# A change to a kernel

A Trainium2 kernel in raw Bass. Each change is traced through the code before it is run; then its result is given, and at the end why.

## The inputs

The reference program's inputs, by name, type and shape:

~~~text
L0_attn_x: float32 [32, 256, 128]
L0_attn_W_qkv: float32 [128, 384]
L0_attn_W_out: float32 [128, 128]
L0_ffn_router_w: float32 [8, 128]
L0_ffn_w1: float32 [128, 1536]
L0_ffn_w2: float32 [1536, 128]
~~~

## The kernel

This version passes the check below. Parts that the changes do not touch are left out, as marked.

~~~python
from contextlib import ExitStack
import numpy as np
import concourse.bass as bass
from concourse import mybir
F32 = mybir.dt.float32
F32R = mybir.dt.float32r
ALU = mybir.AluOpType
ACT = mybir.ActivationFunctionType
AX = mybir.AxisListType
B, T, D = 32, 256, 128
P = 128
RT = T // P
BG = 2
TG = BG * RT
NTOK = TG * P
NG = B // BG
NT = B * RT
HEADS, HD = 16, 8
HALF = HD // 2
WIDTHS = [128] * 4 + [256] * 4
EXP = len(WIDTHS)
WTOT = sum(WIDTHS)
NC = WTOT // P
CQ = NC // TG
STAGE = NC // 2
PLACES = 2 * NC
DOWN_BEHIND = 9
AHEAD_FROM, AHEAD = 2, 2
EXPERT = [e for e, w_ in enumerate(WIDTHS) for _ in range(w_ // P)]
TOPK = 2
PAD = 96
PIECES = [(0, 2), (2, 4), (4, 6), (6, 8)]
PIECE_FROM = [sum(WIDTHS[:e0]) // P for e0, _ in PIECES]
PIECE_TO = [sum(WIDTHS[:e1]) // P for _, e1 in PIECES]
TINY = 1.2e-38
ROOT_CUT = 2e-19
KVW = D + HEADS
ROPE_BASE = 500000.0
EPS = 1e-5
SHIFT = 5
T_FIRST, T_LAST = -3, NG + SHIFT
# ... lines 42 to 54 left out
    def value(self):
        return self.i * self.a + self.c
# ... lines 57 to 60 left out
def value(v):
    return v.value if isinstance(v, Step) else v
# ... lines 63 to 65 left out
def live(n):
    return first(n) >= 0 and last(n) < NG
def first_time(stream, n):
    return stream and not isinstance(n, Step) and n == 0
# ... lines 70 to 76 left out
def pipeline(eng, iteration):
    for t in range(T_FIRST, T_LAST + 1):
        iteration(t, t % 2)
# ... lines 80 to 101 left out
    where, at = {}, 0
# ... lines 103 to 106 left out
CONST, WHERE = constant_columns()
def build(nc, x_in, wqkv, wout, router, w1, w2, const, out, rows):
    ctx = ExitStack()
    with ctx:
        def sb(name, shape, dt=F32):
            return ctx.enter_context(nc.sbuf_tensor(name, shape, dt))
        def sem(name):
            return ctx.enter_context(nc.semaphore(name))
        FFN = ("f1", "f2")
        STREAMS = ("f1", "at", "f2")
# ... lines 117 to 189 left out
        bank = [ctx.enter_context(nc.psum_tensor(f"bank{i}", [P, 512], F32)) for i in range(8)]
# ... lines 191 to 246 left out
        A = {n: sem(f"s_a_{n}") for n in names}
        other = {"f1": "f2", "f2": "f1"}
        off = {"f1": 0, "f2": SHIFT}
        def turns(s, t):
            return done(t + 1 + (1 if s == "f2" else 0) - off[other[s]])
        def alone(s, t):
            return not live(t + 1 - SHIFT) if s == "f1" else not live(t + 2)
        def ahead(s, n):
            return s == "f1" and AHEAD_FROM <= n < AHEAD_FROM + AHEAD
        def final(s, n):
            return s == "f2" and n == NG - 1
        def lonely(s, n):
# ... lines 259 to 278 left out
        def _(sp):
            def load(n, u):
                g, before = value(n), value((n - u) * 8)
                if due((n - u) * 8):
                    sp.wait_ge(s_load[u], before)
                    sp.sem_inc(s_gate_sp, 1)
                sp.dma_start(x_rows[:, bass.ds(g * BG, BG), :], x_dram[:, bass.ds(g * BG, BG), :]) \
                    .then_inc(s_load[u], 16)
            def load_pairs(n, trips):
                with sp.Fori(0, trips) as i:
                    for u in range(2):
                        load(Step(i, 2, n + u, trips), u)
            def broadcast(s, n):
                if not live(n):
                    return
                made, read, written = value(n + 1), value(n * 16), value(n * 16 + 16)
                used = [value(n * NC - (NC - c)) for c in PIECE_TO]
                sp.wait_ge(s_gr[s], made)
                sp.sem_inc(s_gate_sp, 1)
                if due(n):
                    for arrived in s_ga[s]:
                        sp.wait_ge(arrived, read)
                        sp.sem_inc(s_gate_sp, 1)
                sp.dma_start(rows[s].rearrange("e (k p) -> (e k) p", k=TG), g_row[s][:]).then_inc(s_gd[s], 16)
                sp.wait_ge(s_gd[s], written)
                sp.sem_inc(s_gate_sp, 1)
                if s == "f2" and not due(n):
                    sp.wait_ge(s_w1lo, 1)
                    sp.wait_ge(s_w2lo, 1)
                    sp.wait_ge(s_wa_lo, 1)
                for k, (e0, e1) in enumerate(PIECES):
                    if due(n):
                        sp.wait_ge(s_z[s], used[k])
                        sp.sem_inc(s_gate_sp, 1)
                    flat = rows[s][e0:e1].rearrange("e t -> (e t)").unsqueeze(0)
                    sp.dma_start(g_all[s][:, e0:e1, :].rearrange("p e t -> p (e t)"),
                                 flat.to_broadcast([P, (e1 - e0) * NTOK])).then_inc(s_ga[s][k], 16)
            def last_store():
                for b in range(BG):
                    sp.wait_ge((s_out_half, s_x["f2"])[b], (1, NG)[b])
                    half = slice((NG - 1) * BG + b, (NG - 1) * BG + b + 1)
                    sp.dma_start(o_dram[:, half, :], x_rows[:, half, :]).then_inc(s_store, 16)
            def store(n):
                if not live(n):
                    return
                g, final = value(n), value(n + 1)
                sp.wait_ge(s_x["f2"], final)
                sp.sem_inc(s_gate_sp, 1)
                sp.dma_start(o_dram[:, bass.ds(g * BG, BG), :], x_rows[:, bass.ds(g * BG, BG), :]) \
                    .then_inc(s_store, 16)
            def iteration(t, par):
                broadcast("f2", t + 1 - SHIFT)
                broadcast("f1", t + 2)
                if first_time(True, t + 2):
                    load_pairs(4, 3)
                if first_time(True, t + 1):
                    load_pairs(10, NG // 2 - 5)
                if final("f2", t - 1 - SHIFT):
                    last_store()
                elif alone("f2", t - 2):
                    store(t - 1 - SHIFT)
                if not alone("f2", t - 1):
                    store(t - SHIFT)
            first_part = WHERE["expert"][1]
            load(0, 0)
            sp.dma_start(w1_raw, w1).then_inc(s_w1, 16)
            load(1, 1)
            sp.dma_start(con[:, first_part:], const[:, first_part:]).then_inc(s_con, 16)
            sp.dma_start(w2_raw.rearrange("p (c d) -> p c d", c=NC), w2.rearrange("(c p) d -> p c d", p=P)) \
                .then_inc(s_w2, 16)
            load(2, 0)
            sp.dma_start(wqkv_raw, wqkv).then_inc(s_wqkv, 16)
            sp.dma_start(wout_sb[:], wout).then_inc(s_wout, 16)
            load(3, 1)
            pipeline(sp, iteration)
            sp.wait_ge(s_store, (NG + BG - 1) * 16)
        @block.tensor
        def _(pe):
            mm = nc.tensor.matmul
            def tp_free(t, pos):
# ... lines 359 to 364 left out
                if due(n[2]):
                    pe.wait_ge(s_xT["at"], value(n[2]))
                if due(n[3]):
                    pe.wait_ge(s_ex["f2"], value(n[3]))
                if due(n[4]):
                    pe.wait_ge(s_gr["f1"], value(n[4]))
            def transpose(s, n, t, pos):
                if not live(n):
                    return
                pe.wait_ge(s_xn[s], value(n + 1))
                tp_free(t, pos)
                for k in range(TG):
                    i = nc.tensor.transpose(tp[:, k * P:(k + 1) * P], xn[s][:, k, :], ident)
                i.then_inc(s_t[s], 1)
            def weight_rows(s, n, t, pos):
                if not live(n):
                    return
                pe.wait_ge(s_gt[s], value(n + 1))
                tp_free(t, pos)
                nc.tensor.transpose(tp[0:EXP * TG, 0:P], g_tok[s][:].rearrange("p e k -> p (e k)"), ident) \
                    .then_inc(s_ct[s], 1)
            def logits(s, n):
                if not live(n):
                    return
                pe.wait_ge(s_xT[s], value(n + 1))
                if first_time(s == "f1", n):
                    pe.wait_ge(s_router, 16)
                for k in range(TG):
                    i = mm(tp[:, k * P:k * P + PAD], xT[s][:, k * P:(k + 1) * P], router_sb[:], start=True, stop=True)
                i.then_inc(s_logit[s], 1)
            def up(s, n, c, t, par):
                u = (par + 1 + off[s]) % 2
                if c == 0:
# ... lines 398 to 412 left out
            def down(s, n, c):
# ... lines 414 to 417 left out
                if c == 0:
# ... lines 419 to 421 left out
                    elif s == "f2" and aside(s, n):
                        pe.wait_ge(s_x["f1"], NG)
                    elif not two_banks and n >= 1:
                        pe.wait_ge(s_x[s], n)
# ... lines 426 to 433 left out
                if c % CQ == CQ - 1:
                    i.then_inc(s_p2[s], 1)
            def back(s, n):
                if not live(n):
                    return
                pe.wait_ge(s_yT[s], value(n + 1))
                o = y_bank(s, n)
                for k in range(TG):
                    i = nc.tensor.transpose(o[:, k * D:(k + 1) * D], yT[:, k * P:(k + 1) * P], ident)
                i.then_inc(s_y[s], 1)
            def last_back():
                for b, (there, ready) in enumerate(((a1, s_yT["f2"]), (a2, s_yT_last))):
                    pe.wait_ge(ready, (NG, 1)[b])
                    for k in range(b * RT, (b + 1) * RT):
                        i = nc.tensor.transpose(there[:, k * D:(k + 1) * D], yT[:, k * P:(k + 1) * P], ident)
                    i.then_inc((s_x_last, s_y["f2"])[b], 1)
            def quarter(t, j, par):
                for place in range(CQ * j, CQ * (j + 1)):
                    for s, n, c, ago in chunks(t, place):
                        up(s, n, c, t - ago, (par + ago) % 2)
                    for s, n, c, ago in chunks(t, place, DOWN_BEHIND):
                        down(s, n, c)
# ... lines 456 to 459 left out
            def q(n):
                if not live(n):
                    return
                pe.wait_ge(s_lo["at"], value(n + 1))
                if first_time(True, n):
                    pe.wait_ge(s_wa_lo, 1)
# ... lines 466 to 468 left out
                split_product(a0[:], [(wq_hi[:], hi), (wq_hi[:], lo), (wq_lo[:], hi)]).then_inc(A["q"], 1)
            def kv(n, b):
                if not live(n):
                    return
                if b == 0:
                    if due(n):
                        pe.wait_ge(A["x2"], value(n))
                else:
                    if due(n):
                        pe.wait_ge(A["atT"], value(n))
                for r in range(RT):
                    c = slice((b * RT + r) * P, (b * RT + r + 1) * P)
                    hi, lo = x_hi["at"][0][:, c], x_lo["at"][0][:, c]
                    i = split_product((a2, a1)[b][:, r * 2 * D:(r + 1) * 2 * D],
                                      [(hi, wkv_hi[:]), (lo, wkv_hi[:]), (hi, wkv_lo[:])])
                i.then_inc(A["kv"], 1)
            def keep_busy(spare_bank, count):
                for _ in range(count):
                    nc.tensor.transpose(spare_bank[:, 0:P], ident, ident)
            def state(n):
                if not live(n):
                    return
                pe.wait_ge(A["v"], value(n * BG + BG))
                if alone("f2", n + 1):
                    keep_busy(a1, 16)
                pe.wait_ge(A["kf"], value(n + 1))
                pe.wait_ge(A["qf"], value(n + 1))
                if first_time(True, n):
                    pe.wait_ge(s_set, 1)
                for b in range(BG):
                    for r in range(RT):
                        k = b * RT + r
                        i = mm(a1[:, b * 2 * D:b * 2 * D + D + 1], kf[:, k, :], v_sb[:, k, :],
                               start=(r == 0), stop=(r == RT - 1))
                i.then_inc(A["state"], 1)
            def attend(n):
                if not live(n):
                    return
                pe.wait_ge(A["kvs"], value(n + 1))
# ... lines 508 to 512 left out
                i.then_inc(A["nd"], 1)
            def attn_transpose(n):
                if not live(n):
                    return
                pe.wait_ge(A["attn"], value(n + 1))
                for k in range(TG):
                    i = nc.tensor.transpose(a1[:, k * P:(k + 1) * P], attn[:, k, :], ident)
                i.then_inc(A["at"], 1)
            def out_proj(n):
                if not live(n):
                    return
                pe.wait_ge(A["atT"], value(n + 1))
                if first_time(True, n):
                    pe.wait_ge(s_wout, 16)
                for k in range(TG):
                    i = mm(a2[:, k * D:(k + 1) * D], attnT[:, k * P:(k + 1) * P], wout_sb[:], start=True, stop=True)
                i.then_inc(A["y"], 1)
            pe.wait_ge(s_ident, 16)
            keep_busy(a2, 36)
            def iteration(t, par):
                transpose("f1", t + 2, t, 0)
                quarter(t, 0, par)
                state(t - 2)
                logits("f1", t + 2)
                if first_time(True, t + 2):
                    keep_busy(a2, 36)
                if first_time(True, t + 1):
                    keep_busy(a2, 16)
                quarter(t, 1, par)
                weight_rows("f2", t + 1 - SHIFT, t, 1)
                attend(t - 2)
                quarter(t, 2, par)
                transpose("at", t - 1, t, 2)
                quarter(t, 3, par)
                attn_transpose(t - 2)
                if alone("f1", t - 1):
                    back("f1", t)
                if not alone("f2", t - 1):
                    back("f2", t - SHIFT)
                transpose("f2", t + 2 - SHIFT, t, 3)
                quarter(t, 4, par)
                out_proj(t - 2)
                q(t - 1)
                logits("f2", t + 2 - SHIFT)
                quarter(t, 5, par)
                weight_rows("f1", t + 2, t, 4)
                quarter(t, 6, par)
                kv(t - 1, 0)
                kv(t - 1, 1)
                quarter(t, 7, par)
                if final("f2", t - SHIFT):
                    last_back()
                elif alone("f2", t - 1):
                    back("f2", t - SHIFT)
                if not alone("f1", t):
                    back("f1", t + 1)
            pipeline(pe, iteration)
        @block.scalar
        def _(act):
            fn = nc.scalar.activation
            first_part = WHERE["expert"][1]
            act.dma_start(con[:, 0:first_part], const[:, 0:first_part]).then_inc(s_ident, 16)
            act.wait_ge(s_zero, 1)
            act.dma_start(router_sb[:, 0:EXP], router).then_inc(s_router, 16)
            def norm(s, n):
                if not live(n):
                    return
                act.wait_ge(s_nb[s], value(n + 1))
                if due(n):
                    act.wait_ge(s_t[s], value(n))
                shift, scale, first = nbias[s], rstd[s], 0
                if ahead(s, n):
                    shift, scale, first = nbias_ahead, rstd_ahead, (n - AHEAD_FROM) * TG
                for k in range(TG):
                    tile = x_sb[:, bass.ds(value(n * TG + k), 1), :].rearrange("p a d -> p (a d)")
                    i = fn(xn[s][:, k, :], tile, ACT.Identity, bias=shift[:, first + k:first + k + 1],
                           scale=scale[:, first + k:first + k + 1])
                i.then_inc(s_xn[s], 1)
            def evacuate_x(s, n, t, pos):
                if not live(n):
                    return
                act.wait_ge(s_t[s], value(n + 1))
                for q, m in (("f1", t + 2), ("at", t - 1), ("f2", t + 2 - SHIFT)):
                    m = done(m + 1 if STREAMS.index(q) < pos else m)
                    if due(m):
                        act.wait_ge(s_lo[q], value(m))
                fn(xT[s][:], tp[:], ACT.Copy).then_inc(s_xT[s], 1)
            def exp_logits(s, n):
                if not live(n):
                    return
                act.wait_ge(s_logit[s], value(n + 1))
                if due(n):
                    act.wait_ge(s_odds[s], value(n))
                l = tp[:].rearrange("p (k e) -> p k e", k=TG)[:, :, 0:EXP]
                fn(ex[s][:], l, ACT.Exp, scale=-1.0).then_inc(s_ex[s], 1)
                if due(n):
                    act.wait_ge(s_prob[s], value(n))
                act.wait_ge(s_ex[s], value(n + 1))
                fn(odds[s][:], ex[s][:], ACT.Identity, bias=c_one[:, 0:1]).then_inc(s_odds[s], 1)
            def rows_of_weights(s, n):
                if not live(n):
                    return
                act.wait_ge(s_ct[s], value(n + 1))
                if due(n):
                    act.wait_ge(s_gd[s], value(n * 16))
                fn(g_row[s][:], tp[0:EXP * TG, 0:P], ACT.Relu, bias=c_cut[0:EXP * TG, 0:1]).then_inc(s_gr[s], 1)
            def squares(t, j):
                todo = [k for place in range(CQ * j, CQ * (j + 1)) for k in chunks(t, place)]
                lag = 0 if alone("f2", t if 2 * j >= TG else t - 1) else 1
                for k in range(len(todo) + lag):
                    if k < len(todo):
                        s, n, c, ago = todo[k]
                        h = hid[:, c % STAGE, :]
                        act.wait_ge(s_z[s], value(n * NC + c + 1))
                        fn(h, h, ACT.Square).then_inc(s_sq[s], 1)
                    if k >= lag:
                        s, n, c, ago = todo[k - lag]
                        if c % CQ == 0 or k == lag:
                            m = turns(s, t - ago) * TG + (c // CQ + 1 - TG)
                            if due(m):
                                act.wait_ge(s_p2[other[s]], value(m))
                            m = n * TG + (c // CQ + 1 - TG)
                            if due(m):
                                act.wait_ge(s_p2[s], value(m))
                        act.wait_ge(s_sq[s], value(n * NC + c + 1))
                        fn(h_hi[:, c, :], hid[:, c % STAGE, :], ACT.Copy).then_inc(s_hhi[s], 1)
            def copy_yT(s, n, t):
                if not live(n):
                    return
                act.wait_ge(s_p2[s], value(n * TG + TG))
                if due(n):
                    act.wait_ge(s_y[s], value(n))
                m = done(t - SHIFT + 1) if s == "f1" else done(t + 1)
                if due(m):
                    act.wait_ge(s_y[other[s]], value(m))
                if final(s, n):
                    half = NTOK // 2
                    fn(yT[:, 0:half], y_bank(s, n)[:, 0:half], ACT.Copy, scale=0.5).then_inc(s_yT[s], 1)
                    fn(yT[:, half:], y_bank(s, n)[:, half:], ACT.Copy, scale=0.5).then_inc(s_yT_last, 1)
                else:
                    fn(yT[:], y_bank(s, n)[:], ACT.Copy, scale=0.5).then_inc(s_yT[s], 1)
            def exp_q(n):
                if live(n):
                    act.wait_ge(A["xq"], value(n + 1))
                    fn(eq[:], q_sum, ACT.Exp, bias=minus_one[:, 0:1]).then_inc(A["eq"], 1)
            def exp_k(n):
                if live(n):
                    act.wait_ge(A["xk"], value(n + 1))
                    fn(ek[:], ka[:], ACT.Exp, bias=minus_one[:, 0:1]).then_inc(A["ek"], 1)
            def copy_v(n):
                if not live(n):
                    return
                for b in range(BG):
                    act.wait_ge(A["kb"], value(n * BG + b + 1))
                    if b == 0:
                        if due(n):
                            act.wait_ge(A["state"], value(n))
                    src = (a2, a1)[b][:].rearrange("p (r c) -> p r c", r=RT)[:, :, D:2 * D]
                    fn(v_sb[:, b * RT:(b + 1) * RT, 0:D], src, ACT.Copy).then_inc(A["v"], 1)
            def copy_attnT(n):
                if live(n):
                    act.wait_ge(A["at"], value(n + 1))
                    fn(attnT, a1[:], ACT.Copy).then_inc(A["atT"], 1)
            act.wait_ge(s_pconst, 1)
            fn(spare[:], c_mone[:, 0:TG], ACT.Exp)
            def iteration(t, par):
                n1, n2, n2_last = t + 1, t + 1 - SHIFT, t - SHIFT
                evacuate_x("f1", t + 2, t, 0)
                squares(t - 1, 7)
                norm("at", t - 1)
                exp_logits("f1", t + 2)
                squares(t, 0)
                norm("f2", t + 2 - SHIFT)
                squares(t, 1)
                rows_of_weights("f2", n2)
                if alone("f1", t):
                    evacuate_x("at", t - 1, t, 1)
                if not live(t - SHIFT):
                    norm("f1", t + 3)
                if alone("f1", t - 1):
                    copy_yT("f1", t, t - 1)
                if not alone("f1", t):
                    evacuate_x("at", t - 1, t, 1)
                if not alone("f2", t - 1):
                    copy_yT("f2", n2_last, t)
                squares(t, 2)
                squares(t, 3)
                copy_attnT(t - 2)
                evacuate_x("f2", t + 2 - SHIFT, t, 2)
                if live(t - SHIFT):
                    norm("f1", t + 3)
                exp_logits("f2", t + 2 - SHIFT)
                squares(t, 4)
                squares(t, 5)
                rows_of_weights("f1", t + 2)
                if first_time(True, t + 3):
                    act.wait_ge(s_w1, 16)
                    fn(w1_hi[:], w1_raw, ACT.Copy).then_inc(s_w1hi, 1)
                if first_time(True, t + 2):
                    act.wait_ge(s_w2, 16)
                    fn(w2_hi[:], w2_raw.rearrange("p (c d) -> p c d", c=NC), ACT.Copy).then_inc(s_w2hi, 1)
                if not alone("f1", t):
                    copy_yT("f1", n1, t)
                if alone("f2", t - 1):
                    copy_yT("f2", n2_last, t)
                squares(t, 6)
                exp_q(t - 1)
                copy_v(t - 1)
                exp_k(t - 1)
            minus_one = c_mone
            pipeline(act, iteration)
        @block.gpsimd
        def _(pool):
            gp = nc.gpsimd
            gp.memset(router_sb[:], 0.0).then_inc(s_zero, 1)
            gp.memset(c_eps[:], EPS)
            gp.memset(c_mhalf[:], -0.5)
            gp.memset(c_half[:], 0.5)
            gp.memset(c_one[:], 1.0)
            gp.memset(c_cut[:], -ROOT_CUT)
            gp.memset(c_mone[:], -1.0).then_inc(s_pconst, 1)
            pool.wait_ge(s_pconst, 1)
            def inv_std(s, n):
                if not live(n) or ahead(s, n):
                    return
                pool.wait_ge(s_mv[s], value(n + 1))
                gp.tensor_tensor(ve[s][:], mv[s][:, :, 1], c_eps[:, 0:TG], ALU.add).then_inc(s_ve[s], 1)
                gp.tensor_tensor(nm[s][:], mv[s][:, :, 0], c_mone[:, 0:TG], ALU.mult).then_inc(s_ve[s], 1)
                pool.wait_ge(s_ve[s], value(n * 2 + 2))
                gp.tensor_tensor(rstd[s][:], ve[s][:], c_mhalf[:, 0:TG], ALU.pow).then_inc(s_rstd[s], 1)
                pool.wait_ge(s_rstd[s], value(n + 1))
                gp.tensor_tensor(nbias[s][:], nm[s][:], rstd[s][:], ALU.mult).then_inc(s_nb[s], 1)
            def inv_std_ahead():
                last = AHEAD_FROM + AHEAD
                pool.wait_ge(s_mv["f1"], last)
                gp.tensor_tensor(ve_ahead[:], mv_ahead[:, :, 1], c_eps[:], ALU.add).then_inc(s_ve["f1"], AHEAD)
                gp.tensor_tensor(nm_ahead[:], mv_ahead[:, :, 0], c_mone[:], ALU.mult).then_inc(s_ve["f1"], AHEAD)
                pool.wait_ge(s_ve["f1"], last * 2)
                gp.tensor_tensor(rstd_ahead[:], ve_ahead[:], c_mhalf[:], ALU.pow).then_inc(s_rstd["f1"], AHEAD)
                pool.wait_ge(s_rstd["f1"], last)
                gp.tensor_tensor(nbias_ahead[:], nm_ahead[:], rstd_ahead[:], ALU.mult).then_inc(s_nb["f1"], AHEAD)
            def low_part(s, n, par):
                if not live(n):
                    return
                u = par if nx[s] == 2 else 0
                pool.wait_ge(s_hi[s], value(n + 1))
                gp.tensor_tensor(x_lo[s][u][:], xT[s][:], x_hi[s][u][:].bitcast(F32), ALU.subtract).then_inc(s_lo[s], 1)
            def root_of_weights(s, n):
                if not live(n):
                    return
                pool.wait_ge(s_cwt[s], value(n + 1))
                gp.tensor_tensor(root[s][:], cwt[s][:], c_half[:], ALU.pow).then_inc(s_root[s], 1)
            def remainders(t, *places):
                for place in places:
                    for s, n, c, _ in chunks(t, place):
                        if final(s, n) and c == NC - 1:
                            continue
                        pool.wait_ge(s_hhi[s], value(n * NC + c + 1))
                        gp.tensor_tensor(h_lo[:, c, :], hid[:, c % STAGE, :], h_hi[:, c, :].bitcast(F32),
                                         ALU.subtract).then_inc(s_hlo[s], 1)
            def iteration(t, par):
                remainders(t - 1, 21, 22)
                low_part("f1", t + 2, par)
                remainders(t - 1, 23)
                remainders(t, 0, 1)
                inv_std("f1", t + 3)
                remainders(t, 2, 3, 4)
                if alone("f1", t):
                    root_of_weights("f1", t + 2)
                    low_part("at", t - 1, 0)
                    remainders(t, 5, 6, 7, 8, 9, 10)
                else:
                    remainders(t, 5, 6)
                    root_of_weights("f1", t + 2)
                    remainders(t, 7)
                    low_part("at", t - 1, 0)
                    remainders(t, 8, 9, 10)
                low_part("f2", t + 2 - SHIFT, (par + SHIFT) % 2)
                remainders(t, 11)
                remainders(t, 12, 13, 14, 15)
                inv_std("at", t)
                remainders(t, 16, 17, 18)
                root_of_weights("f2", t + 2 - SHIFT)
                remainders(t, 19)
                inv_std("f2", t + 3 - SHIFT)
                remainders(t, 20)
                if first_time(True, t + 2):
                    pool.wait_ge(s_w2hi, 1)
                    gp.tensor_tensor(w2_lo[:], w2_raw.rearrange("p (c d) -> p c d", c=NC),
                                     w2_hi[:].bitcast(F32), ALU.subtract).then_inc(s_w2lo, 1)
                    inv_std_ahead()
            pipeline(pool, iteration)
        @block.vector
        def _(dve):
            v = nc.vector
            v.memset(v_sb[:, :, D:D + 1], 1.0).then_inc(s_set, 1)
            v.memset(best["f1"][:, :, 0:1], 1e-20)
            v.memset(best["f2"][:, :, 0:1], 1e-20).then_inc(s_floor, 1)
            dve.wait_ge(s_floor, 1)
            def split_w1():
                dve.wait_ge(s_w1hi, 1)
                v.tensor_tensor(w1_lo[:], w1_raw, w1_hi[:].bitcast(F32), ALU.subtract).then_inc(s_w1lo, 1)
            def split_attention_weights():
                dve.wait_ge(s_wqkv, 16)
                wq, wkv = wqkv_raw[:, 0:D], wqkv_raw[:, D:3 * D]
                v.tensor_copy(wq_hi[:], wq)
                v.tensor_copy(wkv_hi[:], wkv).then_inc(s_wa_hi, 1)
                dve.wait_ge(s_wa_hi, 1)
                v.tensor_tensor(wq_lo[:], wq, wq_hi[:].bitcast(F32), ALU.subtract)
                v.tensor_tensor(wkv_lo[:], wkv, wkv_hi[:].bitcast(F32), ALU.subtract).then_inc(s_wa_lo, 1)
            def stats(s, n, par):
                if not live(n) or ahead(s, n):
                    return
                if s == "f1":
                    dve.wait_ge(s_load[par], value(n * 8 + (16 - 8 * par)))
                elif s == "at":
                    dve.wait_ge(s_x["f1"], value(n + 1))
                else:
                    dve.wait_ge(A["x2"], value(n + 1))
                if due(n):
                    dve.wait_ge(s_nb[s], value(n))
                dve.sem_inc(s_gate, 1)
                for k in range(TG):
                    tile = x_sb[:, bass.ds(value(n * TG + k), 1), :].rearrange("p a d -> p (a d)")
                    i = v.bn_stats(bn[s][:, k, :], tile)
                i.then_inc(s_bn[s], 1)
            def stats_ahead():
# ... lines 840 to 844 left out
                for n in range(AHEAD_FROM, AHEAD_FROM + AHEAD):
# ... lines 846 to 848 left out
                    i.then_inc(s_mv["f1"], 1)
            def mean_variance(s, n):
                if not live(n) or ahead(s, n):
                    return
                dve.wait_ge(s_bn[s], value(n + 1))
                dve.sem_inc(s_gate, 1)
                for k in range(TG):
                    i = v.bn_aggr(mv[s][:, k, :], bn[s][:, k, :])
                i.then_inc(s_mv[s], 1)
            def high_part(s, n, par):
                if not live(n):
                    return
                u = par if nx[s] == 2 else 0
                dve.wait_ge(s_xT[s], value(n + 1))
                v.tensor_copy(x_hi[s][u][:], xT[s][:]).then_inc(s_hi[s], 1)
            def take_sigmoid(s, n):
                if live(n):
                    dve.wait_ge(s_odds[s], value(n + 1))
                    v.reciprocal(prob[s][:], odds[s][:]).then_inc(s_prob[s], 1)
            def best_two(s, n):
                if not live(n):
                    return
                dve.wait_ge(s_prob[s], value(n + 1))
                dve.sem_inc(s_gate, 1)
                for k in range(TG):
                    i = v.max(best[s][:, k, 1:], prob[s][:, k, :])
                i.then_inc(s_best[s], 1)
            def where_two(s, n):
                if not live(n):
                    return
# ... lines 879 to 885 left out
                v.reciprocal(rtot[s][:], tot[s][:]).then_inc(s_rtot[s], 1)
            def weigh_two(s, n, step):
                if not live(n):
                    return
                if step == 0:
                    dve.wait_ge(s_rtot[s], value(n + 1))
                    v.tensor_tensor(cw[s][:], best[s][:, :, 1:1 + TOPK], rtot[s][:].unsqueeze(2).to_broadcast([P, TG, TOPK]),
                                    ALU.mult).then_inc(s_cw[s], 1)
                elif step == 1:
                    dve.wait_ge(s_cw[s], value(n + 1))
                    v.tensor_scalar(cwt[s][:], cw[s][:], TINY, 0.0, ALU.max, ALU.add, accum_out=cw_sum[s][:]) \
                        .then_inc(s_cwt[s], 1)
            def choose_two(s, n):
                if not live(n):
                    return
                dve.wait_ge(s_which[s], value(n + 1))
                v.tensor_tensor(chosen[s][:], which[s][:, :, 0:TOPK].unsqueeze(3).to_broadcast([P, TG, TOPK, EXP]),
                                expert, ALU.is_equal).then_inc(s_chosen[s], 1)
            def spread_roots(s, n, step):
                if not live(n):
                    return
                if step == 0:
                    dve.wait_ge(s_root[s], value(n + 1))
                    dve.wait_ge(s_chosen[s], value(n + 1))
                    v.tensor_tensor(pick[s][:], chosen[s][:], root[s][:].unsqueeze(3).to_broadcast([P, TG, TOPK, EXP]),
                                    ALU.mult).then_inc(s_pick[s], 1)
                elif step == 1:
                    dve.wait_ge(s_pick[s], value(n + 1))
                    if due(n):
                        dve.wait_ge(s_ct[s], value(n))
                    v.tensor_reduce(g_tok[s][:].rearrange("p e k -> p k e"), pick[s][:].rearrange("p k i e -> p k e i"),
                                    AX.X, ALU.add).then_inc(s_gt[s], 1)
            def weighted(t, place):
                for s, n, c, ago in chunks(t, place):
                    if c in PIECE_FROM:
                        dve.wait_ge(s_ga[s][PIECE_FROM.index(c)], value(n * 16 + 16))
                    m = n * NC + (c - STAGE + 1)
                    if due(m):
                        dve.wait_ge(s_hlo[s], value(m))
                    m = turns(s, t - ago) * NC + (c - STAGE + 1)
                    if c < STAGE and due(m):
                        dve.wait_ge(s_hlo[other[s]], value(m))
                    dve.wait_ge(s_p1[s], value(n * NC + c + 1))
                    v.scalar_tensor_tensor(hid[:, c % STAGE, :], hp[c % 2][:], 0.0, g_all[s][:, EXPERT[c], :],
                                           ALU.max, ALU.mult).then_inc(s_z[s], 1)
            def add_moe(s, n):
                if live(n):
                    y = y_bank(s, n)
                    dve.wait_ge(s_y[s], value(n + 1))
                    tiles = x_sb[:, bass.ds(value(n * TG), TG), :]
                    v.tensor_tensor(tiles, y[:].rearrange("p (k d) -> p k d", k=TG), tiles, ALU.add) \
                        .then_inc(s_x[s], 1)
            def last_remainder():
                dve.wait_ge(s_hhi["f2"], NG * NC)
                v.tensor_tensor(h_lo[:, NC - 1, :], hid[:, (NC - 1) % STAGE, :], h_hi[:, NC - 1, :].bitcast(F32),
                                ALU.subtract).then_inc(s_lo_last, 1)
            def last_add():
                for b, (there, made) in enumerate(((a1, s_x_last), (a2, s_y["f2"]))):
                    dve.wait_ge(made, (1, NG)[b])
                    tiles = x_sb[:, (NG - 1) * TG + b * RT:(NG - 1) * TG + (b + 1) * RT, :]
                    part = there[:, b * BG * P:(b + 1) * BG * P].rearrange("p (k d) -> p k d", k=RT)
                    v.tensor_tensor(tiles, part, tiles, ALU.add).then_inc((s_out_half, s_x["f2"])[b], 1)
            def rope_q_sin(n):
                if live(n):
                    if first_time(True, n):
                        dve.wait_ge(s_con, 16)
                    dve.wait_ge(A["q"], value(n + 1))
                    for here, there in ((0, P // 2), (P // 2, 0)):
                        i = v.tensor_tensor(qb[here:here + P // 2], q_sum[there:there + P // 2],
                                            sin_q[there:there + P // 2], ALU.mult)
                    i.then_inc(A["qb"], 1)
            def rope_q_cos(n):
                if live(n):
                    v.tensor_tensor(q_sum, q_sum, cos_q, ALU.mult).then_inc(A["qa"], 1)
            def rope_q_sum(n):
                if not live(n):
                    return
                dve.wait_ge(A["qa"], value(n + 1))
                dve.wait_ge(A["qb"], value(n + 1))
                v.scalar_tensor_tensor(q_sum, q_sum, 1.0, qb[:], ALU.add, ALU.add).then_inc(A["xq"], 1)
            def q_features(n):
                if live(n):
                    dve.wait_ge(A["eq"], value(n + 1))
                    if due(n):
                        dve.wait_ge(A["nd"], value(n))
                    v.scalar_tensor_tensor(qf[:].rearrange("p (b t) -> p b t", b=BG), eq[:], 1.0, q_sum, ALU.min, ALU.max) \
                        .then_inc(A["qf"], 1)
            def rope_k(n, b):
                if not live(n):
                    return
                dve.wait_ge(A["kv"], value(n * BG + b + 1))
                if b == 0:
                    if due(n):
                        dve.wait_ge(A["kf"], value(n))
                k = (a2, a1)[b][:].rearrange("p (r c) -> p r c", r=RT)[:, :, 0:D]
                tiles = slice(b * RT, (b + 1) * RT)
                v.tensor_tensor(ka[:, tiles, :], k, cos_k, ALU.mult).then_inc(A["ka"], 1)
                swapped = k.rearrange("p r (w c) -> p r w c", w=2)[:, :, ::-1, :]
                v.tensor_tensor(kb[:, tiles, :].rearrange("p r (w c) -> p r w c", w=2), swapped,
                                sin_k.rearrange("p r (w c) -> p r w c", w=2), ALU.mult).then_inc(A["kb"], 1)
            def rope_k_sum(n):
                if live(n):
                    dve.wait_ge(A["kb"], value(n * BG + BG))
                    v.scalar_tensor_tensor(ka[:], ka[:], 1.0, kb[:], ALU.add, ALU.add).then_inc(A["xk"], 1)
            def k_features(n):
                if live(n):
                    dve.wait_ge(A["ek"], value(n + 1))
                    v.scalar_tensor_tensor(kf[:], ek[:], 1.0, ka[:], ALU.min, ALU.max).then_inc(A["kf"], 1)
            def mask_state(n):
                if not live(n):
                    return
                dve.wait_ge(A["state"], value(n + 1))
                st = a1[:].rearrange("p (b c) -> p b c", b=BG)
                v.tensor_tensor(kvm[:, :, 0:D], st[:, :, 0:D], same_head, ALU.mult).then_inc(A["kvm"], 1)
                v.tensor_tensor(kvm[:, :, D:KVW], st[:, :, D:D + 1].to_broadcast([P, BG, HEADS]), in_head, ALU.mult) \
                    .then_inc(A["kvs"], 1)
            def normalise(n, step):
                if not live(n):
                    return
                if step == 0:
                    dve.wait_ge(A["nd"], value(n + 1))
                    for b in range(BG):
                        nd = (a2, a0)[b][:].rearrange("p (r c) -> p r c", r=RT)
                        i = v.tensor_scalar(den[:, b * RT:(b + 1) * RT, :], nd[:, :, D:KVW], 1e-6, None, ALU.max)
                    i.then_inc(A["den"], 1)
                elif step == 1:
                    dve.wait_ge(A["den"], value(n + 1))
                    v.reciprocal(rden[:], den[:]).then_inc(A["rden"], 1)
                elif step == 2:
                    dve.wait_ge(A["rden"], value(n + 1))
                    for b in range(BG):
                        nd = (a2, a0)[b][:].rearrange("p (r c) -> p r c", r=RT)
                        i = v.tensor_tensor(attn[:, b * RT:(b + 1) * RT, :].rearrange("p r (h c) -> p r h c", h=HEADS),
                                            nd[:, :, 0:D].rearrange("p r (h c) -> p r h c", h=HEADS),
                                            rden[:, b * RT:(b + 1) * RT, :].unsqueeze(3)
                                            .to_broadcast([P, RT, HEADS, HD]), ALU.mult)
                    i.then_inc(A["attn"], 1)
            def add_attention(n):
                if live(n):
                    dve.wait_ge(A["y"], value(n + 1))
                    tiles = x_sb[:, bass.ds(value(n * TG), TG), :]
                    v.tensor_tensor(tiles, a2[:].rearrange("p (k d) -> p k d", k=TG), tiles, ALU.add).then_inc(A["x2"], 1)
            def iteration(t, par):
                p2 = (par + SHIFT) % 2
                n1, n2, n2_last = t + 2, t + 2 - SHIFT, t + 1 - SHIFT
                if first_time(True, t + 1):
                    split_attention_weights()
                if final("f2", t - 1 - SHIFT):
                    last_remainder()
                    last_add()
                elif alone("f2", t - 2):
                    add_moe("f2", t - 1 - SHIFT)
                k_features(t - 2)
                q_features(t - 2)
                weighted(t, 0)
                high_part("f1", n1, par)
                spread_roots("f2", n2_last, 0)
                weighted(t, 1)
                spread_roots("f2", n2_last, 1)
                weighted(t, 2)
                if not alone("f1", t - 1):
                    add_moe("f1", t)
                weighted(t, 3)
                stats("f1", t + 3, (par + 1) % 2)
                weighted(t, 4)
                take_sigmoid("f1", n1)
                mean_variance("f1", t + 3)
# ... lines 1053 to 1066 left out
                normalise(t - 2, 2)
                weighted(t, 10)
                high_part("at", t - 1, 0)
                choose_two("f1", n1)
                weighted(t, 11)
                weighted(t, 12)
                high_part("f2", n2, p2)
                spread_roots("f1", n1, 0)
                weighted(t, 13)
                spread_roots("f1", n1, 1)
                if first_time(True, t + 2):
                    stats_ahead()
                weighted(t, 14)
                if alone("f1", t - 1):
                    add_moe("f1", t)
                if not alone("f2", t - 1):
                    add_moe("f2", t - SHIFT)
                weighted(t, 15)
                rope_q_sin(t - 1)
                weighted(t, 16)
                take_sigmoid("f2", n2)
                stats("at", t, 0)
                weighted(t, 17)
                mean_variance("at", t)
                best_two("f2", n2)
                weighted(t, 18)
                add_attention(t - 2)
                where_two("f2", n2)
                weighted(t, 19)
                rope_q_cos(t - 1)
                weigh_two("f2", n2, 0)
                weighted(t, 20)
                rope_q_sum(t - 1)
                stats("f2", t + 3 - SHIFT, 0)
                weigh_two("f2", n2, 1)
                weighted(t, 21)
                mean_variance("f2", t + 3 - SHIFT)
                choose_two("f2", n2)
                rope_k(t - 1, 0)
                weighted(t, 22)
                rope_k(t - 1, 1)
                weighted(t, 23)
                rope_k_sum(t - 1)
            pipeline(dve, iteration)
_INS = ["x", "wqkv", "wout", "router", "w1", "w2", "const"]
def kernel(L0_attn_x, L0_attn_W_qkv, L0_attn_W_out, L0_ffn_router_w, L0_ffn_w1, L0_ffn_w2):
    import concourse.bacc as bacc
    from concourse.bass_utils import run_bass_kernel_spmd
    w = np.asarray(L0_attn_W_qkv).reshape(D, 3, HEADS, 2, HALF)
    qk = w[:, 0:2].transpose(0, 1, 3, 2, 4).reshape(D, 2 * D)
    arrays = {
        "x": np.ascontiguousarray(L0_attn_x),
        "wqkv": np.ascontiguousarray(np.concatenate([qk, w[:, 2].reshape(D, D)], 1)),
        "wout": np.ascontiguousarray(L0_attn_W_out),
        "router": np.ascontiguousarray(np.asarray(L0_ffn_router_w).T),
        "w1": np.ascontiguousarray(L0_ffn_w1),
        "w2": np.ascontiguousarray(L0_ffn_w2),
        "const": CONST,
    }
    nc = bacc.Bacc("TRN2", target_bir_lowering=False, num_devices=1,
                   dynamic_dma_scratch_size=1024)
    aps = [nc.dram_tensor(f"in_{n}", arrays[n].shape, F32, kind="ExternalInput").ap() for n in _INS]
    out = nc.dram_tensor("out_x", (B, T, D), F32, kind="ExternalOutput").ap()
    rows = {s: nc.dram_tensor(f"rows_{s}", (EXP, NTOK), F32).ap() for s in ("f1", "f2")}
# ... lines 1131 to 1134 left out
~~~

## The check

Each version is built for the chip and then run in the instruction-level simulator with its race detector on. The run must end, and the outputs must be finite and agree with the reference within bounds. A version can fail by a data race, a semaphore race, a deadlock, NaN or inf, wrong values, a read of memory that it has not written, or a refusal by the build. The simulator fills memory that was never written with NaN and refuses most reads of bytes that still belong to an earlier tile.

## Change 1, to the kernel above

~~~diff
--- before.py
+++ after.py
@@ -327,7 +327,8 @@
                 sp.dma_start(o_dram[:, bass.ds(g * BG, BG), :], x_rows[:, bass.ds(g * BG, BG), :]) \
                     .then_inc(s_store, 16)
             def iteration(t, par):
-                broadcast("f2", t + 1 - SHIFT)
+                if not alone("f2", t - 2):
+                    broadcast("f2", t + 1 - SHIFT)
                 broadcast("f1", t + 2)
                 if first_time(True, t + 2):
                     load_pairs(4, 3)
@@ -339,6 +340,8 @@
                     store(t - 1 - SHIFT)
                 if not alone("f2", t - 1):
                     store(t - SHIFT)
+                else:
+                    broadcast("f2", t + 2 - SHIFT)
             first_part = WHERE["expert"][1]
             load(0, 0)
             sp.dma_start(w1_raw, w1).then_inc(s_w1, 16)
@@ -489,7 +492,7 @@
                 if not live(n):
                     return
                 pe.wait_ge(A["v"], value(n * BG + BG))
-                if alone("f2", n + 1):
+                if alone("f2", n + 1) and not alone("f2", n):
                     keep_busy(a1, 16)
                 pe.wait_ge(A["kf"], value(n + 1))
                 pe.wait_ge(A["qf"], value(n + 1))
@@ -529,6 +532,32 @@
                 i.then_inc(A["y"], 1)
             pe.wait_ge(s_ident, 16)
             keep_busy(a2, 36)
+            def lone_iteration(t, par):
+                quarter(t, 0, par)
+                state(t - 2)
+                if not alone("f2", t - 2):
+                    weight_rows("f2", t + 1 - SHIFT, t, 1)
+                transpose("at", t - 1, t, 2)
+                quarter(t, 1, par)
+                attend(t - 2)
+                transpose("f2", t + 2 - SHIFT, t, 3)
+                quarter(t, 2, par)
+                logits("f2", t + 2 - SHIFT)
+                quarter(t, 3, par)
+                attn_transpose(t - 2)
+                q(t - 1)
+                quarter(t, 4, par)
+                out_proj(t - 2)
+                quarter(t, 5, par)
+                kv(t - 1, 0)
+                kv(t - 1, 1)
+                quarter(t, 6, par)
+                weight_rows("f2", t + 2 - SHIFT, t, 4)
+                quarter(t, 7, par)
+                if final("f2", t - SHIFT):
+                    last_back()
+                else:
+                    back("f2", t - SHIFT)
             def iteration(t, par):
                 transpose("f1", t + 2, t, 0)
                 quarter(t, 0, par)
@@ -547,8 +576,7 @@
                 attn_transpose(t - 2)
                 if alone("f1", t - 1):
                     back("f1", t)
-                if not alone("f2", t - 1):
-                    back("f2", t - SHIFT)
+                back("f2", t - SHIFT)
                 transpose("f2", t + 2 - SHIFT, t, 3)
                 quarter(t, 4, par)
                 out_proj(t - 2)
@@ -560,13 +588,9 @@
                 kv(t - 1, 0)
                 kv(t - 1, 1)
                 quarter(t, 7, par)
-                if final("f2", t - SHIFT):
-                    last_back()
-                elif alone("f2", t - 1):
-                    back("f2", t - SHIFT)
                 if not alone("f1", t):
                     back("f1", t + 1)
-            pipeline(pe, iteration)
+            pipeline(pe, lambda t, par: (lone_iteration if t >= NG - 1 else iteration)(t, par))
         @block.scalar
         def _(act):
             fn = nc.scalar.activation
@@ -675,6 +699,28 @@
                     fn(attnT, a1[:], ACT.Copy).then_inc(A["atT"], 1)
             act.wait_ge(s_pconst, 1)
             fn(spare[:], c_mone[:, 0:TG], ACT.Exp)
+            def lone_iteration(t, par):
+                squares(t - 1, 7)
+                norm("at", t - 1)
+                squares(t, 0)
+                if not alone("f2", t - 2):
+                    rows_of_weights("f2", t + 1 - SHIFT)
+                evacuate_x("at", t - 1, t, 1)
+                norm("f2", t + 2 - SHIFT)
+                squares(t, 1)
+                evacuate_x("f2", t + 2 - SHIFT, t, 2)
+                squares(t, 2)
+                exp_logits("f2", t + 2 - SHIFT)
+                squares(t, 3)
+                copy_attnT(t - 2)
+                squares(t, 4)
+                exp_q(t - 1)
+                squares(t, 5)
+                squares(t, 6)
+                copy_v(t - 1)
+                rows_of_weights("f2", t + 2 - SHIFT)
+                copy_yT("f2", t - SHIFT, t)
+                exp_k(t - 1)
             def iteration(t, par):
                 n1, n2, n2_last = t + 1, t + 1 - SHIFT, t - SHIFT
                 evacuate_x("f1", t + 2, t, 0)
@@ -693,8 +739,7 @@
                     copy_yT("f1", t, t - 1)
                 if not alone("f1", t):
                     evacuate_x("at", t - 1, t, 1)
-                if not alone("f2", t - 1):
-                    copy_yT("f2", n2_last, t)
+                copy_yT("f2", n2_last, t)
                 squares(t, 2)
                 squares(t, 3)
                 copy_attnT(t - 2)
@@ -713,14 +758,12 @@
                     fn(w2_hi[:], w2_raw.rearrange("p (c d) -> p c d", c=NC), ACT.Copy).then_inc(s_w2hi, 1)
                 if not alone("f1", t):
                     copy_yT("f1", n1, t)
-                if alone("f2", t - 1):
-                    copy_yT("f2", n2_last, t)
                 squares(t, 6)
                 exp_q(t - 1)
                 copy_v(t - 1)
                 exp_k(t - 1)
             minus_one = c_mone
-            pipeline(act, iteration)
+            pipeline(act, lambda t, par: (lone_iteration if t >= NG - 1 else iteration)(t, par))
         @block.gpsimd
         def _(pool):
             gp = nc.gpsimd
@@ -801,7 +844,19 @@
                     gp.tensor_tensor(w2_lo[:], w2_raw.rearrange("p (c d) -> p c d", c=NC),
                                      w2_hi[:].bitcast(F32), ALU.subtract).then_inc(s_w2lo, 1)
                     inv_std_ahead()
-            pipeline(pool, iteration)
+            def lone_iteration(t, par):
+                remainders(t - 1, 21, 22, 23)
+                remainders(t, 0, 1, 2, 3, 4)
+                low_part("at", t - 1, 0)
+                remainders(t, 5, 6, 7, 8, 9, 10)
+                low_part("f2", t + 2 - SHIFT, (par + SHIFT) % 2)
+                remainders(t, 11, 12)
+                root_of_weights("f2", t + 2 - SHIFT)
+                remainders(t, 13, 14, 15)
+                inv_std("at", t)
+                remainders(t, 16, 17, 18, 19, 20)
+                inv_std("f2", t + 3 - SHIFT)
+            pipeline(pool, lambda t, par: (lone_iteration if t >= NG - 1 else iteration)(t, par))
         @block.vector
         def _(dve):
             v = nc.vector
@@ -1030,11 +1085,6 @@
                 n1, n2, n2_last = t + 2, t + 2 - SHIFT, t + 1 - SHIFT
                 if first_time(True, t + 1):
                     split_attention_weights()
-                if final("f2", t - 1 - SHIFT):
-                    last_remainder()
-                    last_add()
-                elif alone("f2", t - 2):
-                    add_moe("f2", t - 1 - SHIFT)
                 k_features(t - 2)
                 q_features(t - 2)
                 weighted(t, 0)
@@ -1079,8 +1129,7 @@
                 weighted(t, 14)
                 if alone("f1", t - 1):
                     add_moe("f1", t)
-                if not alone("f2", t - 1):
-                    add_moe("f2", t - SHIFT)
+                add_moe("f2", t - SHIFT)
                 weighted(t, 15)
                 rope_q_sin(t - 1)
                 weighted(t, 16)
@@ -1107,7 +1156,59 @@
                 rope_k(t - 1, 1)
                 weighted(t, 23)
                 rope_k_sum(t - 1)
-            pipeline(dve, iteration)
+            def lone_iteration(t, par):
+                n2 = t + 2 - SHIFT
+                if final("f2", t - 1 - SHIFT):
+                    last_remainder()
+                    last_add()
+                if not alone("f2", t - 2):
+                    k_features(t - 2)
+                    q_features(t - 2)
+                weighted(t, 0)
+                if not alone("f2", t - 2):
+                    spread_roots("f2", n2 - 1, 0)
+                    spread_roots("f2", n2 - 1, 1)
+                elif not final("f2", t - 1 - SHIFT):
+                    add_moe("f2", t - 1 - SHIFT)
+                weighted(t, 2)
+                mask_state(t - 2)
+                weighted(t, 4)
+                high_part("at", t - 1, 0)
+                weighted(t, 6)
+                normalise(t - 2, 0)
+                normalise(t - 2, 1)
+                weighted(t, 8)
+                normalise(t - 2, 2)
+                weighted(t, 10)
+                high_part("f2", n2, (par + SHIFT) % 2)
+                take_sigmoid("f2", n2)
+                best_two("f2", n2)
+                where_two("f2", n2)
+                weighted(t, 12)
+                rope_q_sin(t - 1)
+                weigh_two("f2", n2, 0)
+                weigh_two("f2", n2, 1)
+                weighted(t, 14)
+                rope_q_cos(t - 1)
+                choose_two("f2", n2)
+                rope_q_sum(t - 1)
+                weighted(t, 16)
+                add_attention(t - 2)
+                stats("at", t, 0)
+                mean_variance("at", t)
+                weighted(t, 18)
+                spread_roots("f2", n2, 0)
+                rope_k(t - 1, 0)
+                spread_roots("f2", n2, 1)
+                rope_k(t - 1, 1)
+                weighted(t, 20)
+                rope_k_sum(t - 1)
+                stats("f2", t + 3 - SHIFT, 0)
+                mean_variance("f2", t + 3 - SHIFT)
+                weighted(t, 22)
+                q_features(t - 1)
+                k_features(t - 1)
+            pipeline(dve, lambda t, par: (lone_iteration if t >= NG - 1 else iteration)(t, par))
 _INS = ["x", "wqkv", "wout", "router", "w1", "w2", "const"]
 def kernel(L0_attn_x, L0_attn_W_qkv, L0_attn_W_out, L0_ffn_router_w, L0_ffn_w1, L0_ffn_w2):
     import concourse.bacc as bacc
~~~

### Trace

1. The diff, hunk by hunk.
   - SP `iteration`: f2 broadcasts move earlier for high groups (`rows`, `g_all`, `s_gr`, `s_gd`, `s_ga`, `s_z`).
   - PE `state`: `keep_busy(a1, 16)` is limited to fewer n (bank a1).
   - PE `lone_iteration`: a new order of quarters, attention steps, f2 transposes, weight rows and `back("f2")`; it uses tp, a0, a1, a2 and the y banks.
   - PE `iteration`: f2 `back` becomes unconditional and its tail form goes. The pipeline picks `lone_iteration` for `t >= NG - 1`.
   - ACT: a new `lone_iteration` (squares, norm, evacuations, copies), the f2 `copy_yT` made unconditional, and the same switch.
   - Pool: a new `lone_iteration` (remainders, low parts, roots, inv_std) and the same switch.
   - DVE `iteration`: `last_remainder`, `last_add` and the late f2 `add_moe` are removed; f2 `add_moe` becomes unconditional.
   - DVE `lone_iteration`: new, with the same switch.

2. Constants. `B = 32` and `BG = 2` give NG = 16. WTOT = 4·128 + 4·256 = 1536, so NC = 12, TG = 4, CQ = 3, and there are 24 places. `T_FIRST, T_LAST = -3, NG + SHIFT` gives t = -3..21. The lone form runs for t = 15..21 and the ordinary form for t = -3..14. `alone("f2", t)` is `not live(t + 2)`, true at the top end from t = 14. `alone("f1", t)` is `not live(t - 4)`, true for t < 4 and for t ≥ 20.

3. SP broadcasts: is each f2 group sent exactly once? `if not alone("f2", t - 2)` holds up to t = 15 and sends n = t-4, so 0..11 at t = 4..15. The `else` runs for t ≥ 15 and sends n = t-3, so 12 at t = 15, 13 at t = 16 and 15 at t = 18. At t = -3 and -2 the `else` also runs, but with negative n, which is not live. Every group goes once and in order, behind the same waits on `s_gr`, `s_ga` and `s_z`.

4. PE `state`: `alone("f2", n + 1) and not alone("f2", n)` selects n = 13 at the top end. `keep_busy` writes a1 after `pe.wait_ge(A["v"], 28)`. `copy_v` reaches that count only after waiting for `A["kb"]` of both halves, so both the K and V reads of a1 are behind it.

5. PE use of tp in the lone form. `tp_free` is partly left out. The printed positions 2 to 4 wait on `s_xT["at"]`, `s_ex["f2"]` and `s_gr["f1"]`. At t = 15, `weight_rows("f2", 12, t, 4)` moves f2 weight rows to position 4. Whether the unseen line holds the t = 16 transpose for `s_gr["f2"]` = 13 is not printed, so nothing is settled from it.

6. Weighted places: the DVE lone form calls only even places, while PE and Pool still walk all 24. `chunks` is left out. The lag rule in `squares`, which switches on `alone("f2", t if 2 * j >= TG else t - 1)`, fits a lone f2 spaced over two half iterations. Whether odd places are empty rests on unseen lines.

7. f2 additions on DVE. The ordinary form runs `add_moe("f2", t - SHIFT)` to t = 14, so n ≤ 9. The lone form runs `add_moe("f2", t - 1 - SHIFT)` at t = 16..20, giving n = 10..14. At t = 21 `final("f2", 15)` runs `last_remainder` and `last_add`. The count is complete: `s_x["f2"]` reaches 16.

8. k and q features: the ordinary form covers n = t-2 ≤ 12. The lone form at t = 15 does 13 at the top and 14 at the end, and t = 16 does 15 at the end. Each is done once. Spread roots: the ordinary form does f2 n = t-4 ≤ 10; t = 15 does 11 at the top and 12 later; then 13 to 15 follow. This is complete too.

9. f1 work at the switch: is every f1 operation for n = 15 still issued somewhere?
   - PE: `back("f1", t + 1)` at t = 14 handles n = 15, and `s_y["f1"]` can reach 16.
   - ACT: `copy_yT("f1", n1, t)` with n1 = t + 1 = 15 runs at t = 14.
   - DVE: `add_moe("f1", t)` stands twice in the ordinary form, under `if not alone("f1", t - 1)` after `weighted(t, 2)` and under `if alone("f1", t - 1)` after `weighted(t, 14)`. Both take n = t. At t = 14 that is n = 14, so `s_x["f1"]` reaches 15.
   - n = 15 was handled at t = 15, where `alone("f1", 14)` is `not live(10)`, false, so the first form fired. Iteration 15 now runs `lone_iteration`. Its text, printed in full, has only one `add_moe`, with "f2". Nothing there adds f1.

10. Could lines 1053 to 1066, left out of the ordinary form, supply it? Those lines stand before `weighted(t, 10)`, and in the last ordinary trip, t = 14, PE issues `back("f1", 15)` only after quarter 7. The printed calls already cover n = 0..14 once each and, in the passing code, n = 15 at t = 15. A further call there would have added n = 15 twice in the passing code. The missing increment is not there.

11. Who waits for the missing increment? The lone DVE form at t = 15 calls `stats("at", t, 0)` with n = 15, which is live. Its line is `dve.wait_ge(s_x["f1"], value(n + 1))`, so s_x["f1"] ≥ 16. The sole increment of `s_x[s]` for f1 is in `add_moe`, on DVE itself, and it stops at 15. DVE therefore stops at this wait after `add_attention(13)`.

12. What follows. `weighted(15, 18)` and everything later on DVE never issue. `s_bn["at"]` and `s_mv["at"]` stay at 15, so Pool's `inv_std("at", 15)` waits for `s_mv["at"]` ≥ 16. ACT stalls at the latest at `norm("at", 15)` in t = 16, and PE behind it. SP waits for stores that never come. PE's `pe.wait_ge(s_x["f1"], NG)` in `down` names the same count of 16 and could not be met either. No schedule supplies the increment.

13. Could something fail before that? Up to t = 14 the ordinary order is the passing one, since the removed branches were inactive there. At t = 15 the early lone steps keep their own waits: `mask_state` on `A["state"]`, `normalise` on `A["nd"]`, and `high_part` on `s_xT`. The new calls use operands and engines already present in the kernel, so a build refusal has no support. An ordering fault on tp or on the skipped odd places would lie in unseen lines and is only possible.

14. Weighing: the broadcasts, f2 additions and feature steps close by count. The f1 addition for group 15 is lost when the DVE switches form at t = 15, while `stats("at", 15)` still demands `s_x["f1"]` = 16. That is certain on every schedule and ranks above the unseen tp question. The forecast is a hang in iteration 15.

Verdict before the run: it deadlocks (chance of passing: 3 in 100).

### Result

The version deadlocked.

~~~text
DeadlockException: Deadlock detected!
simulate(): machine quiescent with 18 timeline(s) still parked — deadlock:
  core 0 I-13338: parked on SemWait { wait: SyncWait { sync_type: semaphore, id: 210, ant_name: Some("s_x_f1"), wait_mode: sem_ge_imm, wait_value: Some(16), wait_reg: None }, receive_overhead_ns: 11 }
  core 0 I-5258: parked on SemWait { wait: SyncWait { sync_type: semaphore, id: 179, ant_name: Some("s_gt_f2"), wait_mode: sem_ge_imm, wait_value: Some(13), wait_reg: None }, receive_overhead_ns: 12 }
  core 0 I-8409: parked on SemWait { wait: SyncWait { sync_type: semaphore, id: 197, ant_name: Some("s_z_f2"), wait_mode: sem_ge_imm, wait_value: Some(136), wait_reg: None }, receive_overhead_ns: 8 }
  core 0 I-861: parked on SemWait { wait: SyncWait { sync_type: semaphore, id: 183, ant_name: Some("s_gr_f2"), wait_mode: sem_ge_imm, wait_value: Some(13), wait_reg: None }, receive_overhead_ns: 0 }
  core 0 I-9943: parked on SemWait { wait: SyncWait { sync_type: semaphore, id: 126, ant_name: Some("s_mv_at"), wait_mode: sem_ge_imm, wait_value: Some(16), wait_reg: None }, receive_overhead_ns: 35 }
[cut]
~~~

## Trying a fix

Steps 9 to 11 found it: the first parked line, `s_x_f1` at 16, is DVE's `stats("at", 15)`, and the f1 addition for group 15 was lost. The 13s, 136 and `s_mv_at` 16 follow from it. The message is cut.

~~~diff
--- before.py
+++ after.py
@@ -1172,4 +1172,5 @@
                     add_moe("f2", t - 1 - SHIFT)
                 weighted(t, 2)
+                add_moe("f1", t)
                 mask_state(t - 2)
                 weighted(t, 4)
~~~

At t = 15 the call adds group 15 after `weighted(15, 2)`, as in the passing kernel, once PE's `back("f1", 15)` from t = 14 has raised `s_y["f1"]` to 16. `s_x["f1"]` then reaches 16 before `stats("at", 15)`; later trips are not live, so nothing is counted twice. The main risk is a second fault that the early stop hid: a wait order or a race on `tp` or the banks in trips 16 to 21. A pass is more likely than not. Chance of passing: 68 in 100.

The patched version passed the check.

The run confirms that the one missing call was the whole fault for this check; the patched version was not run on a chip. The patch cures the fault: it supplies the addition itself, not only its count. It gives up nothing of the change, and the printed lines show no other place to mend. The forecast's risk on `tp` and the banks did not show up; no hunk of the change was tested alone.

## Why change 1 failed

The rule comes from the code: a counting wait needs all its increments, so every call that is still live in the trips of a special loop body has to be made there, or elsewhere in time for the waits that count it. Before the change, `iteration` ran at t = 15 too, and its `add_moe("f1", t)` stood ahead of `stats("at", t, 0)`. A chip would hang too; the Trainium skill's page on debugging hangs names unsatisfiable semaphore waits as a cause.

The trace in hindsight. The forecast of a hang in iteration 15 was right, and steps 9 to 11 decided it. Step 12 is false in "SP waits for stores that never come": the message has a wait on `s_gr_f2` for 13, and the only printed wait that SP has on that semaphore is in `broadcast`, here for group 12. It is also inexact in placing PE behind ACT: `s_gt_f2` for 13 is the wait of `weight_rows("f2", 12, ...)`, fed by the DVE's own `spread_roots`. Steps 5 and 6 left doubts on hidden lines of `tp_free` and `chunks`. The patched version keeps those orders, so its run settles them for the check only.

To carry over. When a loop body is replaced by a special one for the last trips, list every call of the old body that is still live in any of those trips, here `add_moe("f1", t)` at t = 15, and compare each semaphore's final count with the waits that remain on every engine.
